# A change to a kernel

A Trainium2 kernel in Tile for eight cores. Each change is traced through the code before it is run; then its result is given, and at the end why.

## The inputs

From the reference program:

~~~python
kernel_name = 'mk_conv_seq_d1_conv_nhwc128_f3ea0d'
~~~

The reference program's inputs, by name, type and shape, before any split over the cores:

~~~text
x: bfloat16 [2, 256, 128, 128]
L0_conv_ln_t_w: bfloat16 [128]
L0_conv_ln_t_b: bfloat16 [128]
L0_conv_t_wi: bfloat16 [384, 128]
L0_conv_t_bi: bfloat16 [384]
L0_conv_t_wo: bfloat16 [128, 128]
L0_conv_t_bo: bfloat16 [128]
L0_conv_ln_f_w: bfloat16 [128]
L0_conv_ln_f_b: bfloat16 [128]
L0_conv_f_wi: bfloat16 [384, 128]
L0_conv_f_bi: bfloat16 [384]
L0_conv_f_wo: bfloat16 [128, 128]
L0_conv_f_bo: bfloat16 [128]
L0_conv_ln_n_w: bfloat16 [128]
L0_conv_ln_n_b: bfloat16 [128]
L0_conv_w1: bfloat16 [512, 128]
L0_conv_b1: bfloat16 [512]
L0_conv_w2: bfloat16 [128, 512]
L0_conv_b2: bfloat16 [128]
~~~

## The kernel

This version passes the check below. Lines that stand in the diff are not repeated here, as marked.

~~~python
import numpy as np
import ml_dtypes
from concourse import mybir, bass
from concourse.libnrt import PhysicalAddress, get_fabric, logical_to_physical_core_id
BF = mybir.dt.bfloat16
F32 = mybir.dt.float32
ACT = mybir.ActivationFunctionType
ALU = mybir.AluOpType
EPS = 1e-5
SCALE = 1.0 / float(np.sqrt(32.0))
NEG = -30000.0
P = "L0_conv_"
def input_shard_spec():
    return {}
def peer(arm, rank):
    base = arm.logical - arm.logical % 8
    return PhysicalAddress.from_phys(logical_to_physical_core_id(base + rank, arm.node_id_4))
def mask_of(a, b):
    return get_fabric().get_dma_mask(a.rid, int(a.se_id), b.rid, int(b.se_id))
def kernel(tc, ins, outs):
    nc = tc.nc
    out = outs[0]
    x = ins["x"]
    PE, VE, SC, GP, SP = nc.tensor, nc.vector, nc.scalar, nc.gpsimd, nc.sync
    k = np.arange(128)
    causal = np.where(k[None, :] >= k[:, None], 0.0, NEG)
    fk = 4 * (k % 32) + k // 32
    band = np.where(np.abs(fk[None, :] - fk[:, None]) <= 16, 0.0, NEG)
    cst = np.concatenate([np.eye(128), causal, band], axis=1).astype(ml_dtypes.bfloat16)
    cst_d = nc.inline_tensor(cst)
    rd = nc.dram_tensor("rd", [2, 256, 128, 128], BF)
    import contextlib
    es = contextlib.ExitStack()
    with es:
        pool = lambda name, bufs: es.enter_context(tc.sbuf_pool(name=name, bufs=bufs))
        cp = pool("cp", 1)
        big = pool("big", 1)
        sm = pool("sm", 6)
        mk = pool("mk", 8)
        NB = dict(xh=4, xT=4, q=4, k=4, v=5, pt=10, o=4, ro=3, oT=3, mt=8, hT=4)
        tp = {n: pool("p_" + n, k) for n, k in NB.items() if n != "v"}
        psS = es.enter_context(tc.psum_pool(name="psS", bufs=2))
        psM = es.enter_context(tc.psum_pool(name="psM", bufs=3))
        psH = es.enter_context(tc.psum_pool(name="psH", bufs=1))
        hbank = psH.tile([128, 2, 4, 128], BF, name="hbank")
        h_free = [0, 1]
        xs = big.tile([128, 2, 2, 2048], BF, name="xs")
        xF = big.tile([128, 2, 8, 512], BF, name="xF")
# ... lines 49 to 85 stand in the diff
                in_=x[b, bass.ds(pid * 32, 32), :, :].rearrange("t f c -> (t f c)").rearrange("(m p e) -> p m e", p=128, e=512))
        def exp_ln_table():
            SC.add_instruction(mybir.InstLoadActFuncSet(
                name=nc.get_next_instruction_name(), act_func_set_id=6, ins=[], outs=[]))
        eps_t = cp.tile([128, 1], F32, name="eps_t")
        VE.memset(eps_t[:], EPS)
        ones_row = cp.tile([128, 128], BF, name="ones_row")
        VE.memset(ones_row[:], 0.0)
        VE.memset(ones_row[0:1, :], 1.0)
        def wT(src, n, name, scale=None, keep=False):
            ps = psM.tile([128, n, 128], BF, tag="m", name="ps_" + name)
            for i in range(n):
                PE.transpose(ps[:, i], src[:, i], ident)
            raw = None
            if scale is None or keep:
                raw = cp.tile([128, n, 128], BF, name=name + "_raw")
                VE.tensor_copy(raw[:], ps[:])
            if scale is None:
                return raw, raw
            o = cp.tile([128, n, 128], BF, name=name)
            VE.tensor_scalar_mul(o[:], ps[:], scale)
            return raw, o
        def vec(lhs_list, rhs, add, name, dt=F32):
            n = len(lhs_list)
            ps = psM.tile([128, 512], F32, tag="m", name="psv_" + name)
            for i, l in enumerate(lhs_list):
                PE.matmul(ps[:, i:i + 1], lhsT=l, rhs=rhs, start=True, stop=True)
# ... lines 113 to 172 stand in the diff
        def op(engs, fn, deps=(), acq=(), rel=(), key=0.0, mode=None, ready=0.0):
            o = Op()
            o.engs, o.fn, o.acq, o.rel, o.key, o.mode, o.ready = engs, fn, acq, rel, key, mode, ready
            o.deps = [(d if isinstance(d, tuple) else (d, None)) for d in deps if d is not None]
            o.n = len(ops)
            o.succ = []
            ops.append(o)
            return o
        P_, V_, A_, G_ = "P", "V", "A", "G"
        ENG = {V_: VE, A_: SC, G_: GP, P_: PE}
        def copy_on(e, out_, in_):
            if e == A_:
                SC.copy(out_, in_)
            else:
                ENG[e].tensor_copy(out_, in_)
# ... lines 188 to 197 stand in the diff
                d.hi = h_free.pop(0)
                d.tps = hbank[:, d.hi]
                for i in range(4):
                    PE.transpose(d.tps[:, i], src()[:, i].rearrange("p a b -> p (a b)") if len(src().shape) == 4
                                 else src()[:, i], ident)
            def f2(e):
                h_free.append(d.hi)
                if out_tag is None:
                    view(e, d.tps)
                    return
                t = tp[out_tag].tile([128, 4, 128], BF, name=out_tag, tag=out_tag)
                setattr(d, out_tag, t)
                if view is None:
                    copy_on(e, t[:], d.tps)
                else:
                    view(e, t, d.tps)
            a = op({P_: 280}, f1, deps, acq=["h"], rel=rel, key=key)
            return op(engs, f2, [a], acq=[out_tag] if out_tag else [], rel=["h"], key=key)
        va_free = list(range(NB["v"]))
        def qkv_ops(d, w, xT, key):
            def pq(e):
                d.qp = psM.tile([128, 4, 128], F32, tag="m", name="q_ps")
                PE.matmul(d.qp[:], lhsT=w["wq"], rhs=d.xT[:], start=True, stop=True)
            def eq(e):
                d.q = tp["q"].tile([128, 4, 128], BF, name="q", tag="q")
                if e == A_:
                    SC.activation(d.q[:], d.qp[:], ACT.Identity, bias=w["bq"][:, 0:1])
                else:
                    VE.tensor_scalar_add(d.q[:], d.qp[:], w["bq"][:, 0:1])
            def pk(e):
                d.kp = psM.tile([128, 4, 128], F32, tag="m", name="k_ps")
                PE.matmul(d.kp[:], lhsT=w["wk"], rhs=d.xT[:], start=True, stop=True)
            def ek(e):
                d.k = tp["k"].tile([128, 4, 128], BF, name="k", tag="k")
                copy_on(e, d.k[:], d.kp[:])
            def pv(e):
                d.vp = psM.tile([128, 4, 128], F32, tag="m", name="v_ps")
                for i in range(4):
                    PE.matmul(d.vp[:, i], lhsT=d.xT[:, i], rhs=w["wv"], start=True, stop=True)
            def ev(e):
                d.vi = va_free.pop(0)
                d.v = va[d.vi]
                copy_on(e, d.v[:, :, :, 0:32], d.vp[:].rearrange("p i (h d) -> p i h d", h=4))
            a = op({P_: 270}, pq, [xT], acq=["m"], key=key + 0.1)
            oq = op({A_: 575, V_: 665}, eq, [a], acq=["q"], rel=["m"], key=key + 0.1)
            a = op({P_: 270}, pk, [xT], acq=["m"], key=key + 0.2)
            ok = op({A_: 480, V_: 600}, ek, [a], acq=["k"], rel=["m"], key=key + 0.2)
# ... lines 245 to 279 stand in the diff
            d = St()
            def mk_st(e):
                d.st = mk.tile([128, 16, 6], F32, name="st")
            prev = None
            for n, j in enumerate(js):
                def f(e, n=n, j=j):
                    if n == 0:
                        mk_st(e)
                    stats_raw(d.st, 4 * n, [xs[:, b, h, f * 128:(f + 1) * 128] for f, h in t_tiles(u, j)])
                prev = op({V_: 810}, f, [prev], key=key + 0.01 * n, ready=T_IN[b, u])
            o = fin_ops(lambda: d.st, d, 4 * len(js), [prev], key + 0.05)
            for n, j in enumerate(js):
                tfin[b, u, j] = (d, 4 * n, o)
        t_done = {0: [], 1: []}
        def t_item(b, u, j, key):
            d = St()
# ... lines 296 to 331 stand in the diff
                            dg = d.pr[s, hp_][:, :, 0:384].rearrange("p g (a c) -> p g a c", c=128)[:, :, 0:3:2, :]
# ... lines 333 to 340 stand in the diff
                def mm(o_ps, s=s):
                    for h in range(4):
                        pt = d.pr[s, h // 2]
                        PE.matmul(o_ps[:, 0, h], lhsT=pt[:, h % 2, 0:128], rhs=d.v[:, 2 * s, h], start=True, stop=True)
                        PE.matmul(o_ps[:, 1, h], lhsT=pt[:, h % 2, 128:256], rhs=d.v[:, 2 * s, h], start=True, stop=False)
                        PE.matmul(o_ps[:, 1, h], lhsT=pt[:, h % 2, 256:384], rhs=d.v[:, 2 * s + 1, h], start=False, stop=True)
                    if s == 1:
                        va_free.append(d.vi)
                pvs.append(pv_ops(d, s, mm, [masks[s, 0], masks[s, 1], ov] + pvs[-1:], key + 0.6 + 0.1 * s,
                                  ["pt", "pt"] + (["v"] if s else []), 340))
            def evac(e, ps):
                f0 = 8 * u + j
                dst = sb[b][:].rearrange("p s (q t) -> p s q t", t=32)[:, :, f0:f0 + 5:4, :]
                src = ps.rearrange("p (q h) x -> p q (h x)", q=2).rearrange("p q (s t) -> p s q t", t=32)
                copy_on(e, dst, src)
            o = transp_ops(d, lambda: d.o, None, pvs, key + 0.8, ["o"], {V_: 335, A_: 480}, evac)
            t_done[b].append(o)
        f_x2 = {}
        def f_item(b, m, key):
            d = St()
            w = W["f"]
            xm = xF[:, b, m].rearrange("p (j c) -> p j c", j=4)
            tiles = [xm[:, j] for j in range(4)]
            def f_ro(e):
                rv = rb[b][:].rearrange("p r (a j t) -> p j t r a", j=4, a=4)
                d.ro = tp["ro"].tile([128, 4, 128], BF, name="ro", tag="ro")
                for j in range(4):
# ... lines 368 to 404 stand in the diff
                def fE(e, hp_=hp_):
                    d.pr[hp_] = tp["pt"].tile([128, 2, 512], BF, tag="pt", name="pt")
                    SC.activation(d.pr[hp_][:], d.S[hp_][:], ACT.Exp, scale=SCALE)
                oE.append(op({A_: 910}, fE, [oS], acq=["pt"], rel=["S"], key=key + 0.4, mode="exp"))
            pvs = []
            for i2 in range(2):
                def mm(o_ps, i2=i2):
                    for ii in range(2):
                        i = 2 * i2 + ii
                        for h in range(4):
                            PE.matmul(o_ps[:, ii, h], lhsT=d.pr[h // 2][:, h % 2, i * 128:(i + 1) * 128], rhs=d.v[:, i, h],
                                      start=True, stop=True)
                    if i2 == 1:
                        va_free.append(d.vi)
                pvs.append(pv_ops(d, i2, mm, oE + [ov] + pvs[-1:], key + 0.6, ["pt", "pt", "v"] if i2 else [], 230))
            def perm2(e, t, ps):
                copy_on(e, t[:].rearrange("p j (i a) -> p i j a", i=4), ps.rearrange("p i (j a) -> p i j a", j=4))
            oT = transp_ops(d, lambda: d.o, "oT", pvs, key + 0.8, ["o"], {V_: 335, A_: 480}, perm2)
            def f_p2(e):
                d.p2 = psM.tile([128, 4, 128], F32, tag="m", name="p2_ps")
                PE.matmul(d.p2[:], lhsT=ones_row[:], rhs=w["bo"][:], start=True, stop=True)
                for j in range(4):
# ... lines 427 to 433 stand in the diff
            def f_bn2(e):
                if gi % 2 == 0:
                    gd.st = getattr(gd, "st", {})
                    gd.st[gi // 2] = mk.tile([128, 16, 6], F32, name="st")
                stats_raw(gd.st[gi // 2], 4 * (gi % 2), tiles)
            return op({V_: 810}, f_bn2, [ox2], key=key + 0.95)
        groups_m = [[(0, 0), (0, 1), (0, 2), (0, 3)], [(0, 4), (0, 5), (0, 6), (0, 7)],
                    [(1, 0), (1, 1), (1, 2), (1, 3)], [(1, 4), (1, 5)], [(1, 6), (1, 7)]]
        gof = {bm: (g, i) for g, ms in enumerate(groups_m) for i, bm in enumerate(ms)}
        gds = {}
        def m_pair(g, p, bn2s, key):
            d = St()
            gd = gds[g]
            ofin = fin_ops(lambda: gd.st[p], d, 8, bn2s, key)
            res = []
            last = g == len(groups_m) - 1
            for i in range(2):
# ... lines 451 to 466 stand in the diff
            for p in range(n // 2):
                gl = []
                for ib in range(4):
                    hd = St()
                    def fh(e, p=p, ib=ib, hd=hd):
                        hd.ps = psS.tile([128, 2, 512], F32, tag="S", name="hps")
                        for i in range(2):
                            PE.matmul(hd.ps[:, i], lhsT=W["w1T"][:, ib], rhs=xn[2 * p + i][0].mt[:], start=True, stop=True)
                    def fg(e, p=p, ib=ib, hd=hd):
                        if ib == 0:
                            gd.hT[p] = tp["hT"].tile([128, 4, 2, 512], BF, name="hT", tag="hT")
                        SC.activation(gd.hT[p][:, ib], hd.ps[:], ACT.Gelu, bias=W["b1v"][:, ib:ib + 1])
                    oh = op({P_: 530}, fh, allT + prev[-1:], acq=["S"], rel=["mt", "mt"] if ib == 3 else [], key=key + 0.1)
                    prev.append(oh)
                    gl.append(op({A_: 990}, fg, [oh] + gl[-1:], acq=["hT"] if ib == 0 else [], rel=["S"], key=key + 0.1,
                                 mode=("gelu", g)))
                for i in range(2):
                    b, m = groups_m[g][2 * p + i]
# ... lines 485 to 498 stand in the diff
            LAT, SELF = 190, 130
            cap = dict(NB, S=2, m=3, h=2)
            free = dict(cap)
            t_eng = {e: 0.0 for e in "PVAG"}
            for o in ops:
                o.end = None
            pend = list(ops)
            state = {"mode": "exp", "g": None}
            rels = []
            order = []
            import heapq
            now = 0.0
            gleft = {g: gds[g].left for g in gds}
            while pend:
                best = None
                while rels and rels[0][0] <= now:
                    _, _, names = heapq.heappop(rels)
                    for n_ in names:
                        free[n_] += 1
                nxt = [t for t in t_eng.values() if t > now] + ([rels[0][0]] if rels else [])
                for e in "PVAG":
                    if t_eng[e] > now:
                        continue
                    cand = None
                    for o in pend:
                        if e not in o.engs or (cand is not None and (o.key, o.n) >= (cand.key, cand.n)):
                            continue
                        r = o.ready
                        ok_ = True
                        for dd, lat in o.deps:
                            if dd.end is None:
                                ok_ = False
                                break
                            de, deng = dd.end
                            r = max(r, de + (lat if lat is not None else SELF if deng == e else LAT))
                        if not ok_:
                            continue
                        if r > now:
                            nxt.append(r)
                            continue
                        if any(free[n_] < o.acq.count(n_) for n_ in o.acq):
                            continue
                        if e == "A" and o.mode is not None:
                            if o.mode == "exp" and state["mode"] == "gelu" and gleft[state["g"]] > 0:
                                continue
                        if len(o.engs) > 1:
                            alt = [x for x in o.engs if x != e][0]
                            if max(now, t_eng[alt]) + o.engs[alt] < now + o.engs[e]:
                                continue
                        cand = o
                    if cand is not None:
                        dur = cand.engs[e]
                        if e == "A" and cand.mode is not None:
                            md = "exp" if cand.mode == "exp" else "gelu"
                            if md != state["mode"]:
                                dur += 1290
                                if md == "exp":
                                    order.append((now, lambda e_: exp_ln_table(), None))
                                state["mode"] = md
                            if md == "gelu":
                                state["g"] = cand.mode[1]
                                gleft[state["g"]] -= 1
                        for n_ in cand.acq:
                            free[n_] -= 1
                        cand.end = (now + dur, e)
                        t_eng[e] = now + dur
                        if cand.rel:
                            heapq.heappush(rels, (now + dur + LAT, cand.n, cand.rel))
                        order.append((now, cand.fn, e))
                        pend.remove(cand)
                        best = cand
                        nxt.append(now + dur)
                if best is None:
                    nxt = [t for t in nxt if t > now]
                    assert nxt, ("stuck", now, free, [(o.key, o.engs) for o in pend[:10]])
# ... lines 574 to 580 stand in the diff
                inc = cc.remote_dma_broadcast_einops(rb[b][:], sb[b][:], remote_sem=cc.sems[b],
                                                     rearrange="R p S a -> S p R a")
                cc.wait_inc(cc.sems[b], inc, acquire=[rb[b][:]])
            def send(g):
                b, m0 = groups_m[g][0]
                n = len(groups_m[g])
                sem = cc.sems[2 + g]
                def reg(d, q):
                    t0 = 32 * q + 4 * m0
                    return d[b, t0:t0 + 4 * n, :, :].rearrange("t f c -> (t f c)")
                flat = lambda d, q: reg(d, q).rearrange("(m p e) -> p m e", p=128, e=512)
                lin = lambda d, q: reg(d, q).rearrange("(p e) -> p e", p=16)
                for arm in tc.SwitchCoreId([mybir.EngineType.Pool, mybir.EngineType.SP], n=128):
                    r = arm.logical % 8
                    if r != 0:
                        dst = peer(arm, 0)
                        cc.remote_dma(flat(rd, r), xF[:, b, m0:m0 + n], remote_sem=sem, pid=dst.pnc,
                                      routing_id=dst.rid, dma_engine_mask=mask_of(arm.pa, dst))
                    else:
                        tot = sum(bin(mask_of(peer(arm, q), arm.pa)).count("1") for q in range(1, 8))
                        rows = rd[b].rearrange("(q t) f c -> q t f c", q=8)[:, 4 * m0:4 * (m0 + n)]
                        cc.wait_inc(sem, tot, acquire=[rows[1:8]])
# ... lines 603 to 611 stand in the diff
            for b in range(2):
                for u in range(2):
                    if (b, u) != (0, 0):
                        t_stats(b, u, [0, 1, 2, 3], key - 2.5)
                    for j in range(4):
                        t_item(b, u, j, key)
                        key += 1.0
                exch[b] = op({G_: 1000}, lambda e, b=b: exchange(b), t_done[b], key=key)
            xn, bns = {}, {}
            for b in range(2):
                for m in range(8):
                    o = f_item(b, m, key)
                    g, gi = gof[b, m]
                    bns.setdefault((g, gi // 2), []).append(o)
                    if gi % 2:
                        xn.setdefault(g, []).extend(m_pair(g, gi // 2, bns[g, gi // 2], key + 0.97))
                    if gi == len(groups_m[g]) - 1:
                        m_group(g, xn[g], key + 0.98)
                    key += 1.0
            order = schedule()
            E = mybir.EngineType
            with tc.manual_schedule(engines={E.PE, E.Activation, E.DVE, E.Pool}):
                for _, fn, e in order:
                    fn(e)
~~~

## The check

Each version is built for the chip and then run in the instruction-level simulator with its race detector on. The run must end, and the outputs must be finite and agree with the reference within bounds. A version can fail by a data race, a semaphore race, a deadlock, NaN or inf, wrong values, a read of memory that it has not written, or a refusal by the build. The simulator fills memory that was never written with NaN and refuses most reads of bytes that still belong to an earlier tile. Tile gives a tile its slot at its first write; tiles of one tag take their slots in the order in which the code first writes them, while other ready work may be reordered; a deadlock over slots is found when the kernel is built.

## Change 1, to the kernel above

~~~diff
--- before.py
+++ after.py
@@ -49,37 +49,47 @@
         sb = [big.tile([128, 8, 512], BF, name=f"sb{b}") for b in range(2)]
         rb = [big.tile([128, 8, 512], BF, name=f"rb{b}") for b in range(2)]
         pid = nc.sync.partition_id()
-        for b in range(2):
-            for u in range(2):
-                for h in range(2):
-                    SP.dma_start(
-                        out=xs[:, b, h, u * 1024:(u + 1) * 1024],
-                        in_=x[b, h * 128:(h + 1) * 128, bass.ds(pid * 16 + u * 8, 8), :].rearrange("t f c -> t (f c)"))
+        for h in range(2):
+            SP.dma_start(
+                out=xs[:, 0, h, 0:1024],
+                in_=x[0, h * 128:(h + 1) * 128, bass.ds(pid * 16, 8), :].rearrange("t f c -> t (f c)"))
         cs = cp.tile([128, 384], BF, name="cs")
         SC.dma_start(out=cs[:], in_=cst_d[:, :])
         ident, causal_t, band_t = cs[:, 0:128], cs[:, 128:256], cs[:, 256:384]
-        def load(name, rows):
+        def load(name, rows, q):
             n = rows // 128
             t = cp.tile([128, n, 128], BF, name="ld_" + name)
-            SC.dma_start(out=t[:], in_=ins[P + name][:, :].rearrange("(n p) c -> p n c", p=128))
+            q.dma_start(out=t[:], in_=ins[P + name][:, :].rearrange("(n p) c -> p n c", p=128))
             return t
-        def col(name, n):
+        def col(name, n, q):
             t = cp.tile([128, n], BF, name="col_" + name)
-            SC.dma_start(out=t[:], in_=ins[P + name][:].rearrange("(n p) -> p n", p=128))
+            q.dma_start(out=t[:], in_=ins[P + name][:].rearrange("(n p) -> p n", p=128))
             return t
-        wi_d = {"t": load("t_wi", 384)}
-        lnw = {"t": col("ln_t_w", 1)}
-        lnb = {"t": col("ln_t_b", 1)}
-        bi = {"t": col("t_bi", 3)}
-        wo_d = {"t": load("t_wo", 128)}
-        wi_d["f"] = load("f_wi", 384)
-        lnw["f"], lnb["f"], bi["f"] = col("ln_f_w", 1), col("ln_f_b", 1), col("f_bi", 3)
-        wo_d["f"] = load("f_wo", 128)
-        w1_d = load("w1", 512)
-        lnw["n"], lnb["n"] = col("ln_n_w", 1), col("ln_n_b", 1)
-        b1c = col("b1", 4)
+        def brow(name, q):
+            t = cp.tile([128, 128], BF, name="row_" + name)
+            VE.memset(t[:], 0.0)
+            q.dma_start(out=t[0:1, :], in_=ins[P + name][:].rearrange("(o c) -> o c", o=1))
+            return t
+        wi_d, lnw, lnb, bi, wo_d, row = {}, {}, {}, {}, {}, {}
+        wi_d["t"] = load("t_wi", 384, SC)
+        lnw["t"], lnb["t"], bi["t"] = col("ln_t_w", 1, SC), col("ln_t_b", 1, SC), col("t_bi", 3, SC)
+        for b, u in ((0, 1), (1, 0), (1, 1)):
+            for h in range(2):
+                SP.dma_start(
+                    out=xs[:, b, h, u * 1024:(u + 1) * 1024],
+                    in_=x[b, h * 128:(h + 1) * 128, bass.ds(pid * 16 + u * 8, 8), :].rearrange("t f c -> t (f c)"))
+        wo_d["t"] = load("t_wo", 128, SP)
+        row["t_bo"] = brow("t_bo", SP)
+        wi_d["f"] = load("f_wi", 384, SP)
+        lnw["f"], lnb["f"], bi["f"] = col("ln_f_w", 1, SP), col("ln_f_b", 1, SP), col("f_bi", 3, SP)
+        wo_d["f"] = load("f_wo", 128, SP)
+        row["f_bo"] = brow("f_bo", SP)
+        w1_d = load("w1", 512, SP)
         w2_d = cp.tile([128, 4, 128], BF, name="w2_d")
-        SC.dma_start(out=w2_d[:], in_=ins[P + "w2"][:, :].rearrange("p (n c) -> p n c", n=4))
+        SP.dma_start(out=w2_d[:], in_=ins[P + "w2"][:, :].rearrange("p (n c) -> p n c", n=4))
+        lnw["n"], lnb["n"] = col("ln_n_w", 1, SP), col("ln_n_b", 1, SP)
+        b1c = col("b1", 4, SP)
+        row["b2"] = brow("b2", SP)
         for b in range(2):
             SP.dma_start(
                 out=xF[:, b],
@@ -113,60 +123,42 @@
             o = cp.tile([128, n], dt, name=name)
             VE.tensor_tensor(o[:], ps[:, 0:n], add, ALU.add)
             return o
-        def bias_row(lhs_col, wT_raw, bname, name):
-            row = cp.tile([128, 128], BF, name=name + "_row")
-            VE.memset(row[:], 0.0)
-            SC.dma_start(out=row[0:1, :], in_=ins[P + bname][:].rearrange("(o c) -> o c", o=1))
+        def bias_row(lhs_col, wT_raw, bname, full):
+            r_ = row[bname]
             if lhs_col is not None:
-                ps = psM.tile([128, 512], F32, tag="m", name="psr_" + name)
+                ps = psM.tile([128, 512], F32, tag="m", name="psr_" + bname)
                 PE.matmul(ps[0:1, 0:128], lhsT=lhs_col, rhs=wT_raw, start=True, stop=True)
-                VE.tensor_tensor(row[0:1, :], ps[0:1, 0:128], row[0:1, :], ALU.add)
-            rep = cp.tile([128, 4, 128], BF, name=name)
-            VE.tensor_copy(rep[:], row[:].unsqueeze(1).to_broadcast([128, 4, 128]))
-            return rep
-        W = {}
-        def prep(s):
+                VE.tensor_tensor(r_[0:1, :], ps[0:1, 0:128], r_[0:1, :], ALU.add)
+            rp = cp.tile([128, 4, 128], BF, name="rep_" + bname)
+            rb4 = r_[:].unsqueeze(1).to_broadcast([128, 4, 128])
+            if full:
+                ps = psM.tile([128, 4, 128], F32, tag="m", name="psb_" + bname)
+                PE.matmul(ps[:], lhsT=ones_row[:], rhs=rb4, start=True, stop=True)
+                VE.tensor_copy(rp[:], ps[:])
+            else:
+                VE.tensor_copy(rp[:], rb4)
+            return rp
+        W = {"t": {}, "f": {}}
+        def prep_qkv(s):
             wraw, wT_ = wT(wi_d[s], 3, f"wi{s}", scale=lnw[s][:, 0:1], keep=True)
+            bq = vec([wraw[:, 0]], lnb[s][:, 0:1], bi[s][:, 0:1], f"bq{s}")
+            W[s].update(wq=wT_[:, 0], wk=wT_[:, 1], wv=wT_[:, 2], bq=bq, raw=wraw)
+        def prep_o(s):
             _, woT = wT(wo_d[s], 1, f"wo{s}")
-            bq = vec([wraw[:, 0]], lnb[s][:, 0:1], bi[s][:, 0:1], f"bq{s}")
-            bv = vec([wraw[:, 2]], lnb[s][:, 0:1], bi[s][:, 2:3], f"bv{s}", BF)
-            bo = bias_row(bv[:], woT[:, 0], s + "_bo", f"bo{s}")
-            W[s] = dict(wq=wT_[:, 0], wk=wT_[:, 1], wv=wT_[:, 2], wo=woT[:, 0], bq=bq, bo=bo)
-        prep("t")
+            bv = vec([W[s]["raw"][:, 2]], lnb[s][:, 0:1], bi[s][:, 2:3], f"bv{s}", BF)
+            W[s].update(wo=woT[:, 0], bo=bias_row(bv[:], woT[:, 0], s + "_bo", s == "t"))
         def prep_mlp():
             w1raw, W["w1T"] = wT(w1_d, 4, "w1", scale=lnw["n"][:, 0:1], keep=True)
             _, W["w2T"] = wT(w2_d, 4, "w2")
             W["b1v"] = vec([w1raw[:, i] for i in range(4)], lnb["n"][:, 0:1], b1c[:], "b1v")
-            W["b2r"] = bias_row(None, None, "b2", "b2r")
+            W["b2r"] = bias_row(None, None, "b2", True)
+        prep_qkv("t")
         va = [cp.tile([128, 4, 4, 33], BF, name=f"va{i}") for i in range(NB["v"])]
         for t in va:
             VE.memset(t[:, :, :, 32:33], 1.0)
         def stats_raw(st, i0, aps):
             for i, a in enumerate(aps):
                 VE.bn_stats(st[:, i0 + i, :], a)
-        def fin_a(st, n):
-            t1 = sm.tile([128, 16], F32, name="t1")
-            t2 = sm.tile([128, 16], F32, name="t2")
-            me, mo, ve, vo = st[:, :n, 1], st[:, :n, 4], st[:, :n, 2], st[:, :n, 5]
-            VE.tensor_tensor(t1[:, :n], me, mo, ALU.subtract)
-            VE.scalar_tensor_tensor(t1[:, :n], t1[:, :n], 32.0, t1[:, :n], ALU.mult, ALU.mult)
-            VE.tensor_tensor(t2[:, :n], ve, vo, ALU.add)
-            VE.tensor_tensor(t1[:, :n], t1[:, :n], t2[:, :n], ALU.add)
-            VE.tensor_tensor(t2[:, :n], me, mo, ALU.add)
-            return t1, t2
-        def fin_b(t1, n):
-            rs = mk.tile([128, 16], F32, name="rs")
-            SC.activation(rs[:, :n], t1[:, :n], ACT.Ln, bias=eps_t[:, 0:1], scale=1.0 / 128)
-            SC.activation(rs[:, :n], rs[:, :n], ACT.Exp, scale=-0.5)
-            return rs
-        def fin_c(t2, rs, n):
-            nm = mk.tile([128, 16], F32, name="nm")
-            VE.scalar_tensor_tensor(nm[:, :n], t2[:, :n], -0.5, rs[:, :n], ALU.mult, ALU.mult)
-            return nm
-        def fin(st, n):
-            t1, t2 = fin_a(st, n)
-            rs = fin_b(t1, n)
-            return rs, fin_c(t2, rs, n)
         class Op:
             __slots__ = ("engs", "fn", "deps", "acq", "rel", "key", "n", "ndep", "succ", "ready", "mode", "after", "end")
         ops = []
@@ -188,10 +180,10 @@
         def norm_op(d, tiles, getrn, i0, deps, key, tag, engs=None):
             def f(e):
                 d.xh = tp["xh"].tile([128, 4, 128], BF, name="xh", tag="xh")
-                rs, nm = getrn()
+                mv, rs = getrn()
                 for i, a in enumerate(tiles):
-                    ENG[e].tensor_scalar(d.xh[:, i], a, rs[:, i0 + i:i0 + i + 1], nm[:, i0 + i:i0 + i + 1],
-                                         ALU.mult, ALU.add)
+                    ENG[e].tensor_scalar(d.xh[:, i], a, mv[:, i0 + i, 0:1], rs[:, i0 + i:i0 + i + 1],
+                                         ALU.subtract, ALU.mult)
             return op(engs or {G_: 1690}, f, deps, acq=["xh"], key=key)
         def transp_ops(d, src, out_tag, deps, key, rel, engs, view=None):
             def f1(e):
@@ -245,35 +237,39 @@
             a = op({P_: 290}, pv, [xT, oq, ok], acq=["m"], rel=["xT"], key=key + 0.3)
             ov = op({A_: 480, V_: 600}, ev, [a], acq=["v"], rel=["m"], key=key + 0.3)
             return oq, ok, ov
-        def onorm(o_ps, o_sb, n):
-            r = sm.tile([128, 2, 4], F32, name="r")
-            VE.reciprocal(r[:, :n], o_ps[:, :n, :, 32])
-            VE.tensor_tensor(o_sb, o_ps[:, :n, :, 0:32], r[:, :n].unsqueeze(3).to_broadcast([128, n, 4, 32]), ALU.mult)
         def pv_ops(d, idx, mm, deps, key, rel, dur):
             def f1(e):
                 d.ops_ = getattr(d, "ops_", {})
                 d.ops_[idx] = psM.tile([128, 2, 4, 33], F32, tag="m", name="o_ps")
                 mm(d.ops_[idx])
             def f2(e):
+                d.r = getattr(d, "r", {})
+                d.r[idx] = sm.tile([128, 2, 4], F32, name="r")
+                VE.reciprocal(d.r[idx][:], d.ops_[idx][:, :, :, 32])
+            def f3(e):
                 if idx == 0:
                     d.o = tp["o"].tile([128, 4, 4, 32], BF, name="o_sb", tag="o")
-                onorm(d.ops_[idx], d.o[:, 2 * idx:2 * idx + 2], 2)
+                VE.tensor_tensor(d.o[:, 2 * idx:2 * idx + 2], d.ops_[idx][:, :, :, 0:32],
+                                 d.r[idx][:].unsqueeze(3).to_broadcast([128, 2, 4, 32]), ALU.mult)
             a = op({P_: dur}, f1, deps, acq=["m"], rel=rel, key=key)
-            return op({V_: 620}, f2, [a], acq=["o"] if idx == 0 else [], rel=["m"], key=key)
+            a = op({V_: 115}, f2, [a], acq=["o"] if idx == 0 else [], key=key)
+            return op({V_: 340}, f3, [a], rel=["m"], key=key)
         class St:
             pass
         def t_tiles(u, j):
             return [(f, h) for f in (8 * u + j, 8 * u + 4 + j) for h in range(2)]
         def fin_ops(getst, d, n, deps, key):
             def fa(e):
-                d.t1, d.t2 = fin_a(getst(), n)
+                d.mv = mk.tile([128, 16, 2], F32, name="mv")
+                st = getst()
+                for i in range(n):
+                    VE.bn_aggr(d.mv[:, i], st[:, i])
             def fb(e):
-                d.rs = fin_b(d.t1, n)
-            def fc(e):
-                d.nm = fin_c(d.t2, d.rs, n)
-            a = op({V_: 650}, fa, deps, key=key)
-            b2 = op({A_: 450}, fb, [a], key=key, mode="exp")
-            return op({V_: 80}, fc, [b2], key=key)
+                d.rs = mk.tile([128, 16], F32, name="rs")
+                SC.activation(d.rs[:, :n], d.mv[:, :n, 1], ACT.Ln, bias=eps_t[:, 0:1])
+                SC.activation(d.rs[:, :n], d.rs[:, :n], ACT.Exp, scale=-0.5)
+            a = op({V_: 70 * n}, fa, deps, key=key)
+            return op({A_: 440}, fb, [a], key=key, mode="exp")
         tfin = {}
         T_IN = {(0, 0): 12500, (0, 1): 15500, (1, 0): 18500, (1, 1): 21500}
         def t_stats(b, u, js, key):
@@ -296,36 +292,36 @@
             w = W["t"]
             ds, i0, ofin = tfin[b, u, j]
             tiles = [xs[:, b, h, f * 128:(f + 1) * 128] for f, h in t_tiles(u, j)]
-            on = norm_op(d, tiles, lambda: (ds.rs, ds.nm), i0, [ofin], key, "xh",
+            on = norm_op(d, tiles, lambda: (ds.mv, ds.rs), i0, [ofin], key, "xh",
                          {G_: 1690, V_: 900} if (b, u, j) == (0, 0, 0) else None)
             xT = transp_ops(d, lambda: d.xh, "xT", [on], key + 0.05, ["xh"], {V_: 335, A_: 480})
             oq, ok, ov = qkv_ops(d, w, xT, key)
             d.pr = {}
             masks = {}
-            lastS = None
+            d.S = {}
             for s in range(2):
-                def fS(e, s=s):
-                    d.S = [psS.tile([128, 2, 512], F32, tag="S", name="S") for _ in range(2)]
-                    S = d.S
-                    for hh in range(2):
-                        PE.matmul(S[1][:, hh, 0:384].rearrange("p (a c) -> p a c", c=128)[:, 0:3:2, :], lhsT=ident,
-                                  rhs=causal_t.unsqueeze(1).to_broadcast([128, 2, 128]), start=True, stop=True,
-                                  skip_group_check=True)
-                    for part in range(3):
-                        for h in range(4):
-                            hs = slice(32 * h, 32 * h + 32)
-                            kt, qt = (0, 0) if part == 0 else (0, 1) if part == 1 else (1, 1)
-                            PE.matmul(S[h // 2][:, h % 2, 128 * part:128 * part + 128], lhsT=d.k[hs, 2 * s + kt],
-                                      rhs=d.q[hs, 2 * s + qt], start=h < 2 or part == 1, stop=True,
-                                      skip_group_check=True)
-                oS = op({P_: 760}, fS, [oq, ok, lastS], acq=["S", "S"], rel=["q", "k"] if s == 1 else [],
-                        key=key + 0.4 + 0.1 * s)
-                lastS = oS
                 for hp_ in range(2):
+                    def fS(e, s=s, hp_=hp_):
+                        S = d.S[s, hp_] = psS.tile([128, 2, 512], F32, tag="S", name="S")
+                        if hp_:
+                            for hh in range(2):
+                                PE.matmul(S[:, hh, 0:384].rearrange("p (a c) -> p a c", c=128)[:, 0:3:2, :], lhsT=ident,
+                                          rhs=causal_t.unsqueeze(1).to_broadcast([128, 2, 128]), start=True, stop=True,
+                                          skip_group_check=True)
+                        for part in range(3):
+                            for hh in range(2):
+                                h = 2 * hp_ + hh
+                                hs = slice(32 * h, 32 * h + 32)
+                                kt, qt = (0, 0) if part == 0 else (0, 1) if part == 1 else (1, 1)
+                                PE.matmul(S[:, hh, 128 * part:128 * part + 128], lhsT=d.k[hs, 2 * s + kt],
+                                          rhs=d.q[hs, 2 * s + qt], start=hp_ == 0 or part == 1, stop=True,
+                                          skip_group_check=True)
+                    oS = op({P_: 690 if hp_ else 420}, fS, [oq, ok], acq=["S"],
+                            rel=["q", "k"] if s == 1 and hp_ else [], key=key + 0.4 + 0.1 * s)
                     def fE(e, s=s, hp_=hp_):
                         pt = tp["pt"].tile([128, 2, 512], BF, tag="pt", name="pt")
                         d.pr[s, hp_] = pt
-                        SC.activation(pt[:, :, 0:384], d.S[hp_][:, :, 0:384], ACT.Exp, scale=SCALE)
+                        SC.activation(pt[:, :, 0:384], d.S[s, hp_][:, :, 0:384], ACT.Exp, scale=SCALE)
                     oE = op({A_: 695}, fE, [oS], acq=["pt"], rel=["S"], key=key + 0.4 + 0.1 * s, mode="exp")
                     if hp_ == 0:
                         def fM(e, s=s, hp_=hp_):
@@ -333,8 +329,6 @@
                             GP.affine_select(out=dg, in_=dg, pattern=[[0, 2], [0, 2], [1, 128]], compare_op=ALU.is_ge,
                                              fill=0.0, base=0, channel_multiplier=-1)
                         oE = op({G_: 580}, fM, [oE], key=key + 0.4 + 0.1 * s)
-                    else:
-                        lastS = oE if s == 0 else lastS
                     masks[s, hp_] = oE
             pvs = []
             for s in range(2):
@@ -368,37 +362,42 @@
                     GP.tensor_copy(d.ro[:, j].rearrange("p (t r a) -> p t r a", t=4, r=8), rv[:, j, 4 * m:4 * m + 4])
             def f_p1(e):
                 d.p1 = psM.tile([128, 4, 128], F32, tag="m", name="p1_ps")
-                PE.matmul(d.p1[:], lhsT=ones_row[:], rhs=W["t"]["bo"][:], start=True, stop=True)
                 for j in range(4):
-                    PE.matmul(d.p1[:, j], lhsT=d.ro[:, j], rhs=W["t"]["wo"], start=False, stop=True,
-                              skip_group_check=True)
+                    PE.matmul(d.p1[:, j], lhsT=d.ro[:, j], rhs=W["t"]["wo"], start=True, stop=True)
             def f_x1(e):
                 VE.tensor_tensor(xm, d.p1[:], xm, ALU.add)
             def f_bn(e):
                 d.st = mk.tile([128, 16, 6], F32, name="st")
                 stats_raw(d.st, 0, tiles)
+            def f_pre(e):
+                GP.tensor_tensor(xm, xm, W["t"]["bo"][:], ALU.add)
+            opre = op({G_: 1330}, f_pre, [prep_ops["to"]], key=key - 3, ready=30000.0)
             oro = op({G_: 930}, f_ro, [(exch[b], 20000)], acq=["ro"], key=key)
-            op1 = op({P_: 530}, f_p1, [oro], acq=["m"], rel=["ro"], key=key + 0.02)
-            ox1 = op({V_: 605}, f_x1, [op1], rel=["m"], key=key + 0.03)
+            op1 = op({P_: 270}, f_p1, [oro, prep_ops["to"]], acq=["m"], rel=["ro"], key=key + 0.02)
+            ox1 = op({V_: 605}, f_x1, [op1, opre], rel=["m"], key=key + 0.03)
             obn = op({V_: 810}, f_bn, [ox1], key=key + 0.04)
             ofin = fin_ops(lambda: d.st, d, 4, [obn], key + 0.05)
-            on = norm_op(d, tiles, lambda: (d.rs, d.nm), 0, [ofin], key + 0.06, "xh")
+            on = norm_op(d, tiles, lambda: (d.mv, d.rs), 0, [ofin], key + 0.06, "xh")
             def perm(e, t, ps):
                 copy_on(e, t[:].rearrange("p i (j a) -> p i j a", j=4), ps.rearrange("p j (i a) -> p i j a", i=4))
-            xT = transp_ops(d, lambda: d.xh, "xT", [on], key + 0.07, ["xh"], {V_: 335, A_: 480}, perm)
+            xT = transp_ops(d, lambda: d.xh, "xT", [on, prep_ops["fo"]], key + 0.07, ["xh"], {V_: 335, A_: 480}, perm)
             oq, ok, ov = qkv_ops(d, w, xT, key)
-            def f_S(e):
-                d.S = [psS.tile([128, 2, 512], F32, tag="S", name="S") for _ in range(2)]
-                for hp_ in range(2):
+            d.S = [None, None]
+            oM = []
+            for hp_ in range(2):
+                def f_M(e, hp_=hp_):
+                    d.S[hp_] = psS.tile([128, 2, 512], F32, tag="S", name="S")
                     for hh in range(2):
                         PE.matmul(d.S[hp_][:, hh], lhsT=ident, rhs=band_t.unsqueeze(1).to_broadcast([128, 4, 128]),
                                   start=True, stop=True)
+                oM.append(op({P_: 530}, f_M, [oq, ok] + oM[-1:], acq=["S"], key=key + 0.4))
+            def f_S(e):
                 for i in range(4):
                     for h in range(4):
                         hs = slice(32 * h, 32 * h + 32)
                         PE.matmul(d.S[h // 2][:, h % 2, i * 128:(i + 1) * 128], lhsT=d.k[hs, i],
                                   rhs=d.q[hs, i], start=False, stop=True, skip_group_check=True)
-            oS = op({P_: 1550}, f_S, [oq, ok], acq=["S", "S"], rel=["q", "k"], key=key + 0.4)
+            oS = op({P_: 600}, f_S, oM, rel=["q", "k"], key=key + 0.4)
             d.pr = [None, None]
             oE = []
             for hp_ in range(2):
@@ -427,7 +426,7 @@
                     PE.matmul(d.p2[:, j], lhsT=d.oT[:, j], rhs=w["wo"], start=False, stop=True, skip_group_check=True)
             def f_x2(e):
                 VE.tensor_tensor(xm, d.p2[:], xm, ALU.add)
-            op2 = op({P_: 530}, f_p2, [oT], acq=["m"], rel=["oT"], key=key + 0.85)
+            op2 = op({P_: 530}, f_p2, [oT, prep_ops["fo"]], acq=["m"], rel=["oT"], key=key + 0.85)
             ox2 = op({V_: 605}, f_x2, [op2], rel=["m"], key=key + 0.9)
             g, gi = gof[b, m]
             gd = gds.setdefault(g, St())
@@ -451,16 +450,16 @@
                 b, m = groups_m[g][2 * p + i]
                 dd = St()
                 tiles = [xF[:, b, m, j * 128:(j + 1) * 128] for j in range(4)]
-                on = norm_op(dd, tiles, lambda: (d.rs, d.nm), 4 * i, [ofin], key + 0.01, "xh",
+                on = norm_op(dd, tiles, lambda: (d.mv, d.rs), 4 * i, [ofin], key + 0.01, "xh",
                              {V_: 660, G_: 1690} if last else None)
                 oT = transp_ops(dd, (lambda dd: lambda: dd.xh)(dd), "mt", [on], key + 0.02, ["xh"], {V_: 335, A_: 480})
-                res.append((dd, oT))
+                res.append((dd, oT, on))
             return res
         def m_group(g, xn, key):
             n = len(groups_m[g])
             prev = []
             ys = []
-            allT = [o for _, o in xn]
+            allT = [o for _, o, _ in xn] + [prep_ops["mlp"]]
             gd = gds[g]
             gd.left = n // 2 * 4
             gd.hT = {}
@@ -485,14 +484,17 @@
                     yd = St()
                     def fy(e, p=p, i=i, yd=yd):
                         yd.ps = psM.tile([128, 4, 128], F32, tag="m", name="y_ps")
-                        PE.matmul(yd.ps[:], lhsT=ones_row[:], rhs=W["b2r"][:], start=True, stop=True)
                         for j in range(4):
                             for ib in range(4):
                                 PE.matmul(yd.ps[:, j], lhsT=gd.hT[p][:, ib, i, j * 128:(j + 1) * 128], rhs=W["w2T"][:, ib],
-                                          start=False, stop=True, skip_group_check=True)
+                                          start=ib == 0, stop=ib == 3)
+                    def fb2(e, b=b, m=m):
+                        xm = xF[:, b, m].rearrange("p (j c) -> p j c", j=4)
+                        GP.tensor_tensor(xm, xm, W["b2r"][:], ALU.add)
                     def fa(e, b=b, m=m, yd=yd):
                         VE.tensor_tensor(xF[:, b, m], yd.ps[:].rearrange("p j c -> p (j c)"), xF[:, b, m], ALU.add)
-                    oy = op({P_: 1350}, fy, gl, acq=["m"], rel=["hT"] if i else [], key=key + 0.2)
+                    ob = op({G_: 1330}, fb2, [xn[2 * p + i][2]], key=key + 0.05)
+                    oy = op({P_: 1090}, fy, gl + [ob], acq=["m"], rel=["hT"] if i else [], key=key + 0.2)
                     ys.append(op({V_: 605}, fa, [oy], rel=["m"], key=key + 0.2))
             op({G_: 300}, lambda e: send(g), ys, key=key + 0.3)
         def schedule():
@@ -574,7 +576,7 @@
                     now = min(nxt)
             return order
         groups = [list(range(8))]
-        exch = {}
+        exch, prep_ops = {}, {}
         with tc.collective(replica_groups=groups, shared_outs=[rb[0][:], rb[1][:], rd[:, :, :, :]],
                            sems=2 + len(groups_m)) as cc:
             def exchange(b):
@@ -603,9 +605,14 @@
                         SP.dma_start(out=flat(out, 0), in_=xF[:, b, m0:m0 + n])
                         for q in range(1, 8):
                             SP.dma_start(out=lin(out, q), in_=lin(rd, q))
-            prep("f")
-            prep_mlp()
             exp_ln_table()
+            def prep_all(e):
+                prep_o("t")
+                prep_qkv("f")
+                prep_o("f")
+            po = op({P_: 2500}, prep_all, acq=["m", "m"], rel=["m", "m"], key=2.5, ready=22000.0)
+            pm = op({P_: 2500}, lambda e: prep_mlp(), [po], acq=["m", "m"], rel=["m", "m"], key=4.5, ready=30000.0)
+            prep_ops.update(to=po, fo=po, mlp=pm)
             key = 0.0
             t_stats(0, 0, [0], 0.0)
             t_stats(0, 0, [1, 2, 3], 0.9)
~~~

### Trace

1. Hunks in order.
 - Loads: xs, weights and columns split over SP and SC; new `brow` rows.
 - `prep` split into `prep_qkv` and `prep_o`; `bias_row` gains `full`; fin_a/b/c removed.
 - `norm_op` reads mv, rs.
 - `pv_ops` split into reciprocal and multiply.
 - `fin_ops` uses bn_aggr.
 - `t_item`: one S tile per op (psS, tag S, 2 slots).
 - `f_item`: bias moves to Pool `f_pre`; `f_M` takes S singly.
 - `m_pair`/`m_group`: `fb2` adds b2 on Pool; y starts at ib==0.
 - Preps become ops `po` and `pm`, each taking two "m" slots.

2. Loads. xs[:, 0, h, 0:1024] reads positions pid*16..+8 of the f axis; the second loop covers (0,1), (1,0), (1,1). Together that is all four (b,u) with both h, the same eight DMAs. Names: `row["t_bo"]`, `row["f_bo"]`, `row["b2"]` match `s + "_bo"` and "b2" in `bias_row`. Each row is memset, then row 0 is DMAed; Tile orders the two. Every old weight is still loaded once. No byte loses its writer.

3. `bias_row` with full: `PE.matmul(ps[:], lhsT=ones_row[:], rhs=rb4...)`. ones_row is 1 in partition 0 only, so out[p, n] = r_[0, n] for all p; 4*128 fp32 = 2048 bytes, one bank. "t" and "b2" take this path, and both are used by Pool adds over all partitions. "f" stays row-only, and f_p2 still multiplies it by ones_row. The forms match their users.

4. Statistics. Old variance: t1 = ve + vo + 32*(me-mo)^2, scaled 1/128, so entries 2 and 5 are count*variance over 64 elements. `VE.bn_aggr(d.mv[:, i], st[:, i])` merges one six-value record into [128,2], mean and variance; Ln then needs no 1/128 and adds eps. rs = exp(-0.5 ln(var+eps)). Norm is (x - mean)*rs with `mv[:, i0+i, 0:1]`: both scalars [128,1] fp32, one dtype. For n = 4, i runs 0..3; for t with js of 4, n = 16 fills mv exactly; for m, n = 8 and i0 = 0 or 4. Every entry read is written.

5. Could mk's 8 slots of mv lock up, since schedule() does not count them? mv lives from fa to its last norm. In the old code t1/t2 lived from fa to fc in six slots of sm, across the same ACT step. Pool picks the lower key, so norm i (key+0.06) precedes f_ro of i+1 once ready. During a gelu stretch of 8*990 ns with exp blocked, DVE advances one f item per about 605+810+280 ns, so about four or five. Nine live mv looks out of reach; this is an estimate.

6. `pv_ops`. r is written in f2, read in f3; at most three "m" tiles are live, so at most three r against six slots. "o" is counted at f2, and the tile is made at f3 for idx 0; idx 1 depends on idx 0 through `pvs[-1:]`. d.o exists before its use.

7. `t_item` S. Four ops, (s,hp) = (0,0), (0,1), (1,0), (1,1), share deps and the one resource "S", and keys do not fall, so they issue in that order. q and k are released by (1,1), the last reader. Each holds one S until its own Exp, with no second acquisition of S, so no hold-and-wait over S alone.

8. Accumulation bits in S for hp_=1. Per bank: ident mask with start=True on columns 0-127 and 256-383, part 0 start=False, part 1 start=True, part 2 start=False. The Trainium skill's PSUM page says the part 1 start clears the bits of the whole bank, so part 2 may overwrite its mask. Does the change alter that? Old S[1] for h=2,3 issued the identical sequence to each bank, since h 0 and 1 wrote S[0]. The written-bit history per bank is the same before and after. This is a hazard by that page, but not one this diff introduces, and the earlier version is stated to pass.

9. `f_p1`: four matmuls, start=True, disjoint 128-column ranges of one bank, nothing accumulated afterwards; clearing bits does not remove data. `fy`: for each j, ib 0..3 in order with start at ib==0; group j closes before j+1 starts. Sums stand.

10. Bias placement. `f_pre` adds bo to xm before f_x1 (`[op1, opre]`). `fb2` adds b2 after its norm (`xn[2*p+i][2]`), and `fy` waits for ob before `fa`. The norm therefore sees x2 without b2, as before. All Pool operands are SBUF bf16.

11. Names before reads. po fills W["t"]["wo"], "bo" and all of W["f"] by update of the dict that f_item holds as `w`. opre, op1, xT and op2 carry prep_ops; allT carries mlp. ob has no mlp edge: could it be emitted before `W["b2r"]` exists? pm has key 4.5 and ready 30000; ob has key above 16 and follows an exchange with 20000 ns latency. PE prefers pm once two m slots are free. An early read would need pm starved through the whole t phase.

12. po's slots. It emits about nine m tiles, each read by VE at once, with two slots counted free. Allocation draws from free slots, so one foreign live tile does not block the chain. No list entry waits for a later one.

13. f_M: `acq=["S"]` twice in a chain, so hold-and-wait is possible. Suppose item A's hp 0 ends at t; its hp 1 is ready at t+130 (SELF). If S is free at t and item B's q, k are ready, PE gives B's hp 0 the second S. Then neither can finish and schedule() asserts "stuck". When does it arise? Normally S tiles are released at least 910 ns apart by ACT, and A's hp 0 (530 ns) plus 130 fits inside that, after which A wins by key. That trouble needs an S free and B's q and k ready in the 130 ns between the end of A's hp 0 and the readiness of its hp 1. Pool spends 930+1690 ns per f item before q can exist, plus 1690+1330 ns for the MLP part, so successive items are spaced by more than 2.6 us. The window is open but narrow.

14. f_M against gelu: if hp 0 takes an S during a group, fh goes on with the other. At each release the next fh is ready and has the lower key (k+1.08 against k+1.4), so gleft reaches 0 and Exp resumes.

15. Weighing. No certain fault is found. The riskiest new access is the Pool update of xm in f_pre and fb2, closed by `op({V_: 605}, f_x1, [op1, opre]...)` and `gl + [ob]`. The residual risk is the two-step S acquisition, which would show as a stuck schedule at build. The forecast is a pass with moderate confidence.

Verdict before the run: it passes the check (chance of passing: 66 in 100).

### Result

The version deadlocked.

~~~text
concourse.bass_interp.DeadlockException: Deadlock detected!
Tile mv_3369 (needed by I-3370, InstBNStatsAggregate from kernel.py::266) is waiting for a slot of tag 'mv' (without tag= or offset=, a tile's tag is its name) of pool 'mk' (bufs=8); all of that tag's slots are held by mv_3111, mv_3134, mv_3193, mv_3219, mv_3297, mv_3307, mv_3331, mv_3337.
If the tiles on a line above must be live at the same time, raise bufs= for their tag or give some of them another tag.
Core 0, ins I-3371, InstBNStatsAggregate from kernel.py::266 deadlocked waiting for instruction I-3370, InstBNStatsAggregate from kernel.py::266 to start in instruction I-3371
Core 0, ins I-3372, InstBNStatsAggregate from kernel.py::266 deadlocked waiting for instruction I-3371, InstBNStatsAggregate from kernel.py::266 to start in instruction I-3372
Core 0, ins I-3391, InstTensorTensor from kernel.py::495 deadlocked waiting for instruction I-3373, InstBNStatsAggregate from kernel.py::266 to start in instruction I-3391
Core 0, ins I-3406, InstTensorTensor from kernel.py::495 deadlocked waiting for instruction I-3391, InstTensorTensor from kernel.py::495 to start in instruction I-3406
Core 0, ins I-3432, BassTileSwitchBlock from kernel.py::595 deadlocked waiting for instruction I-3391, InstTensorTensor from kernel.py::495 to complete in instruction I-3432
Core 0, ins I-3432, BassTileSwitchBlock from kernel.py::595 deadlocked waiting for instruction I-3406, InstTensorTensor from kernel.py::495 to complete in instruction I-3432
Core 0, ins I-3694, InstTensorScalarPtr from kernel.py::185 deadlocked waiting for instruction I-3432, BassTileSwitchBlock from kernel.py::595 to start in instruction I-3694
Core 0, ins I-3695, InstTensorScalarPtr from kernel.py::185 deadlocked waiting for instruction I-3694, InstTensorScalarPtr from kernel.py::185 to start in instruction I-3695
Core 0, ins I-3696, InstTensorScalar
~~~

## Trying a fix

The message says that the `mv` tile of I-3370 finds all eight slots of its tag in pool `mk` held. Behind it in DVE order stand the line 495 additions I-3391 and I-3406; the Pool switch block I-3432 waits for both, and Pool's line 185 norm I-3694 waits for I-3432. Norms free `mv`, so the circle closes. Step 5 judged this out of reach. The change set it off with `d.mv = mk.tile(...)`: one tile now lives from the aggregation to the last norm, where `t1`/`t2` had six `sm` slots before `nm` took an `mk` slot. `schedule()` counts neither `mv` nor `rs`, which also waits for norms. The calls number 5 + 16 + 8 = 29. A separate pool of 29 covers both tags without enlarging `st`. The message is cut.

~~~diff
--- before.py
+++ after.py
@@ -38,4 +38,5 @@
         sm = pool("sm", 6)
         mk = pool("mk", 8)
+        fk_ = pool("fk_", 29)
         NB = dict(xh=4, xT=4, q=4, k=4, v=5, pt=10, o=4, ro=3, oT=3, mt=8, hT=4)
         tp = {n: pool("p_" + n, k) for n, k in NB.items() if n != "v"}
@@ -261,10 +262,10 @@
         def fin_ops(getst, d, n, deps, key):
             def fa(e):
-                d.mv = mk.tile([128, 16, 2], F32, name="mv")
+                d.mv = fk_.tile([128, 16, 2], F32, name="mv")
                 st = getst()
                 for i in range(n):
                     VE.bn_aggr(d.mv[:, i], st[:, i])
             def fb(e):
-                d.rs = mk.tile([128, 16], F32, name="rs")
+                d.rs = fk_.tile([128, 16], F32, name="rs")
                 SC.activation(d.rs[:, :n], d.mv[:, :n, 1], ACT.Ln, bias=eps_t[:, 0:1])
                 SC.activation(d.rs[:, :n], d.rs[:, :n], ACT.Exp, scale=-0.5)
~~~

With 29 slots for 29 `fin_ops` calls, no `mv` or `rs` tile waits for a norm, so I-3370 can start and the circle is gone. The two tags take 29 * 192 = 5568 bytes per partition against 1536 before, which should fit beside the large tiles. The `st` and `r` tiles are written and read in DVE order alone and stay few. The remaining risk is a fault in values or in left-out lines that the deadlock hid; a pass is likely. Chance of passing: 82 in 100.

The patched version passed the check.

The run confirms that separate slots for `mv` and `rs` remove the deadlock and that nothing behind it fails the check; the patched version was not run on a chip. The patch cures the fault: 29 slots for 29 calls leave no reuse. It keeps the change whole and gives up some SBUF. `st` in `mk` and `r` in `sm` also stay uncounted in `cap`. The run does not separate `rs` from `mv`, so whether `rs` needed more slots is unproven.

## Why change 1 failed

The rule comes from the code and the message: `manual_schedule` keeps each engine's emission order, so a pool that `cap` leaves out needs slots for every tile that this order keeps live at once.

Before the change `rs` and `nm` also stayed in 8 uncounted slots until the norm. Their later allocation and the lighter Pool load likely protected them: `f_pre` and `fb2` raise the modelled Pool time per item from 4310 to 6970 ns.

On a chip. The build stops while the instructions are being ordered, so no program exists and nothing reaches a chip.

The trace in hindsight. Step 5 reached the right place and closed it on an estimate: "Nine live mv looks out of reach". It counted how far the vector engine advances during a gelu stretch, and not how far Pool falls behind. Its precedent does not carry over either: `t1` and `t2` were done with by `fc`, before any norm. "Pool picks the lower key" left out `f_pre` at `key - 3`, which outranks norms of earlier items once it is ready, and also `fb2` and `send`.

Step 13's count is incomplete: "930+1690" per f item omits the 1330 of `f_pre`. Its possible stuck state over two S slots was not what happened: the message names instructions emitted after `schedule()` had returned, and the patched version, which leaves `f_M` as it was, passed.

Step 15 kept that S risk as the residual one and dropped mv. Step 12 asked whether a list entry waits for a later one only for the "m" tiles. The same question for mv leads through `fa`, `send` and the norm.

To carry over. When a hand-made schedule leaves a pool out of its slot counts, and a change allocates that pool's tiles earlier, keeps them longer or loads the engine that frees them, count the tiles that the emitted order keeps live at once and follow the freeing instruction back through its queue to the blocked allocation.
